# Last expert pass: results scattered straight to token order through an owner table in DRAM, replacing the gather back

A Trainium2 kernel in raw Bass, reviewed for correctness before it was run.

## The reference

~~~python
import numpy as np
import jax
import jax.numpy as jnp
def _softmax(x, axis=-1):
    return jax.nn.softmax(x, axis=axis)
def _gelu(x):
    return jax.nn.gelu(x, approximate=True)
def _silu(x):
    return jax.nn.silu(x)
def _sigmoid(x):
    return jax.nn.sigmoid(x)
def _layernorm(x, axis=-1, eps=1e-05):
    m = jnp.mean(x, axis=axis, keepdims=True)
    v = jnp.var(x, axis=axis, keepdims=True)
    return (x - m) / jnp.sqrt(v + eps)
def _scatter_add(tgt, idx, src, axis=0):
    return tgt.at[idx].add(src)
def _segment_sum(src, seg, n):
    return jax.ops.segment_sum(src, seg, n)
kernel_name = 'mk_seq_preln_d2_jaxref_r8_d94889'
def setup_inputs(seed: int=0):
    np.random.seed(seed)
    _w = jnp.asarray
    def _L0_attn_setup():
        import jax, jax.numpy as jnp
        import numpy as np
        B, T, D = (2, 512, 128)
        H, DK, DV, K = (16, 64, 128, 4)
        EPS = 1e-06
        def _causal_conv_silu(x, w):
            Kw = w.shape[1]
            xp = jnp.pad(x, ((0, 0), (Kw - 1, 0), (0, 0)))
            y = sum((w[:, j] * xp[:, j:j + x.shape[1], :] for j in range(Kw)))
            return jax.nn.silu(y)
        def _l2_norm(x, eps=EPS):
            n = jnp.sqrt(jnp.sum(x * x, axis=-1, keepdims=True))
            return x / jnp.maximum(n, eps)
        def _rms_norm(x, eps=EPS):
            x32 = x.astype(jnp.float32)
            ms = jnp.mean(x32 * x32, axis=-1, keepdims=True)
            return x32 * jax.lax.rsqrt(ms + eps)
        def _gdn_recurrence(q, k, v, alpha, beta):
            def step(S, inp):
                q_t, k_t, v_t, a_t, b_t = inp
                kS = jnp.einsum('bhd,bhdv->bhv', k_t, S)
                kkS = jnp.einsum('bhd,bhv->bhdv', k_t, kS)
                S = a_t[..., None, None] * (S - b_t[..., None, None] * kkS) + jnp.einsum('bhd,bhv->bhdv', k_t, v_t)
                o_t = jnp.einsum('bhdv,bhd->bhv', S, q_t)
                return (S, o_t)
            S0 = jnp.zeros((q.shape[0], H, DK, DV), dtype=jnp.float32)
            tm = lambda a: jnp.moveaxis(a, 1, 0)
            S, o = jax.lax.scan(step, S0, (tm(q), tm(k), tm(v), tm(alpha), tm(beta)))
            return (jnp.moveaxis(o, 0, 1), S)
        key = jax.random.key(seed)
        ks = jax.random.split(key, 13)
        s = lambda d: 1.0 / np.sqrt(d)
        inp = {'x': jax.random.normal(ks[0], (B, T, D), dtype=jnp.float32), 'Wq': jax.random.normal(ks[1], (H * DK, D), dtype=jnp.float32) * s(D), 'Wk': jax.random.normal(ks[2], (H * DK, D), dtype=jnp.float32) * s(D), 'Wv': jax.random.normal(ks[3], (H * DV, D), dtype=jnp.float32) * s(D), 'Wb': jax.random.normal(ks[4], (H, D), dtype=jnp.float32) * s(D), 'Wa': jax.random.normal(ks[5], (H, D), dtype=jnp.float32) * s(D), 'A_log': jax.random.normal(ks[6], (H,), dtype=jnp.float32) * 0.5, 'dt_bias': jax.random.normal(ks[7], (H,), dtype=jnp.float32) * 0.5, 'Wo': jax.random.normal(ks[8], (D, H * DV), dtype=jnp.float32) * s(H * DV), 'conv_q': jax.random.normal(ks[9], (H * DK, K), dtype=jnp.float32) * s(K), 'conv_k': jax.random.normal(ks[10], (H * DK, K), dtype=jnp.float32) * s(K), 'conv_v': jax.random.normal(ks[11], (H * DV, K), dtype=jnp.float32) * s(K)}
        return inp
    _L0_attn_in = _L0_attn_setup()
    def _L0_ffn_setup():
        import jax, jax.numpy as jnp
        import numpy as np
        key = jax.random.key(seed)
        kx, kw = jax.random.split(key)
        x = jax.random.normal(kx, (32, 512, 128), dtype=jnp.float32)
        weight = jax.random.normal(kw, (128, 128), dtype=jnp.float32) * 0.01
        return {'x': x, 'weight': weight}
    _L0_ffn_in = _L0_ffn_setup()
    def _L1_attn_setup():
        import jax, jax.numpy as jnp
        import numpy as np
        B, S, DIN, DIM = (1, 512, 128, 128)
        NH, NKV = (16, 4)
        HD = DIM // NH
        GS = NH // NKV
        key = jax.random.key(seed)
        ks = jax.random.split(key, 5)
        def w(k, shape, fan_in):
            return jax.random.normal(k, shape, jnp.float32) * fan_in ** (-0.5)
        return {'x': jax.random.normal(ks[0], (B, S, DIN), jnp.float32), 'wq': w(ks[1], (DIM, DIN), DIN), 'wk': w(ks[2], (NKV * HD, DIN), DIN), 'wv': w(ks[3], (NKV * HD, DIN), DIN), 'wo': w(ks[4], (DIM, DIM), DIM)}
    _L1_attn_in = _L1_attn_setup()
    def _L1_ffn_setup():
        import jax, jax.numpy as jnp
        import numpy as np
        B, L, D, E, K, DFF = (2, 256, 128, 8, 2, 512)
        key = jax.random.key(seed)
        kx, kr, kg, ku, kd = jax.random.split(key, 5)
        scale = 0.02
        return {'x': jax.random.normal(kx, (B, L, D), dtype=jnp.float32), 'Wr': jax.random.normal(kr, (E, D), dtype=jnp.float32) * scale, 'Wg': jax.random.normal(kg, (E, DFF, D), dtype=jnp.float32) * scale, 'Wu': jax.random.normal(ku, (E, DFF, D), dtype=jnp.float32) * scale, 'Wd': jax.random.normal(kd, (E, D, DFF), dtype=jnp.float32) * scale}
    _L1_ffn_in = _L1_ffn_setup()
    _d = {'L0_attn_x': _L0_attn_in['x'], 'L0_attn_Wq': _L0_attn_in['Wq'], 'L0_attn_Wk': _L0_attn_in['Wk'], 'L0_attn_Wv': _L0_attn_in['Wv'], 'L0_attn_Wb': _L0_attn_in['Wb'], 'L0_attn_Wa': _L0_attn_in['Wa'], 'L0_attn_A_log': _L0_attn_in['A_log'], 'L0_attn_dt_bias': _L0_attn_in['dt_bias'], 'L0_attn_Wo': _L0_attn_in['Wo'], 'L0_attn_conv_q': _L0_attn_in['conv_q'], 'L0_attn_conv_k': _L0_attn_in['conv_k'], 'L0_attn_conv_v': _L0_attn_in['conv_v'], 'L0_ffn_weight': _L0_ffn_in['weight'], 'L1_attn_wq': _L1_attn_in['wq'], 'L1_attn_wk': _L1_attn_in['wk'], 'L1_attn_wv': _L1_attn_in['wv'], 'L1_attn_wo': _L1_attn_in['wo'], 'L1_ffn_Wr': _L1_ffn_in['Wr'], 'L1_ffn_Wg': _L1_ffn_in['Wg'], 'L1_ffn_Wu': _L1_ffn_in['Wu'], 'L1_ffn_Wd': _L1_ffn_in['Wd']}
    _x0 = _d['L0_attn_x']
    _d['L0_attn_x'] = jax.random.normal(jax.random.fold_in(jax.random.key(seed), 1), (8, 256, 128), dtype=_x0.dtype)
    del _x0
    return _d
def reference(L0_attn_x, L0_attn_Wq, L0_attn_Wk, L0_attn_Wv, L0_attn_Wb, L0_attn_Wa, L0_attn_A_log, L0_attn_dt_bias, L0_attn_Wo, L0_attn_conv_q, L0_attn_conv_k, L0_attn_conv_v, L0_ffn_weight, L1_attn_wq, L1_attn_wk, L1_attn_wv, L1_attn_wo, L1_ffn_Wr, L1_ffn_Wg, L1_ffn_Wu, L1_ffn_Wd):
    def _L0_attn_ref(x, Wq, Wk, Wv, Wb, Wa, A_log, dt_bias, Wo, conv_q, conv_k, conv_v):
        import jax, jax.numpy as jnp
        import numpy as np
        B, T, D = (2, 512, 128)
        H, DK, DV, K = (16, 64, 128, 4)
        EPS = 1e-06
        def _causal_conv_silu(x, w):
            Kw = w.shape[1]
            xp = jnp.pad(x, ((0, 0), (Kw - 1, 0), (0, 0)))
            y = sum((w[:, j] * xp[:, j:j + x.shape[1], :] for j in range(Kw)))
            return jax.nn.silu(y)
        def _l2_norm(x, eps=EPS):
            n = jnp.sqrt(jnp.sum(x * x, axis=-1, keepdims=True))
            return x / jnp.maximum(n, eps)
        def _rms_norm(x, eps=EPS):
            x32 = x.astype(jnp.float32)
            ms = jnp.mean(x32 * x32, axis=-1, keepdims=True)
            return x32 * jax.lax.rsqrt(ms + eps)
        def _gdn_recurrence(q, k, v, alpha, beta):
            def step(S, inp):
                q_t, k_t, v_t, a_t, b_t = inp
                kS = jnp.einsum('bhd,bhdv->bhv', k_t, S)
                kkS = jnp.einsum('bhd,bhv->bhdv', k_t, kS)
                S = a_t[..., None, None] * (S - b_t[..., None, None] * kkS) + jnp.einsum('bhd,bhv->bhdv', k_t, v_t)
                o_t = jnp.einsum('bhdv,bhd->bhv', S, q_t)
                return (S, o_t)
            S0 = jnp.zeros((q.shape[0], H, DK, DV), dtype=jnp.float32)
            tm = lambda a: jnp.moveaxis(a, 1, 0)
            S, o = jax.lax.scan(step, S0, (tm(q), tm(k), tm(v), tm(alpha), tm(beta)))
            return (jnp.moveaxis(o, 0, 1), S)
        Bx, Tx = (x.shape[0], x.shape[1])
        q = _causal_conv_silu(x @ Wq.T, conv_q).reshape(Bx, Tx, H, DK)
        k = _causal_conv_silu(x @ Wk.T, conv_k).reshape(Bx, Tx, H, DK)
        v = _causal_conv_silu(x @ Wv.T, conv_v).reshape(Bx, Tx, H, DV)
        q = _l2_norm(q)
        k = _l2_norm(k)
        a_lin = (x @ Wa.T).astype(jnp.float32)
        alpha = jnp.exp(-jnp.exp(A_log) * jax.nn.softplus(a_lin + dt_bias))
        beta = 2.0 * jax.nn.sigmoid(x @ Wb.T)
        o, _S = _gdn_recurrence(q.astype(jnp.float32), k.astype(jnp.float32), v.astype(jnp.float32), alpha, beta)
        o = _rms_norm(o).astype(x.dtype).reshape(Bx, Tx, H * DV)
        return o @ Wo.T
    def _L0_ffn_ref(x, weight):
        import jax, jax.numpy as jnp
        import numpy as np
        b_weight = jnp.sign(weight)
        return jnp.einsum('bsi,oi->bso', x, b_weight)
    def _L1_attn_ref(x, wq, wk, wv, wo):
        import jax, jax.numpy as jnp
        import numpy as np
        B, S, DIN, DIM = (1, 512, 128, 128)
        NH, NKV = (16, 4)
        HD = DIM // NH
        GS = NH // NKV
        b, s, _ = x.shape
        q = (x @ wq.T).reshape(b, s, NKV, GS, HD)
        k = (x @ wk.T).reshape(b, s, NKV, HD)
        v = (x @ wv.T).reshape(b, s, NKV, HD)
        scale = jnp.asarray(HD ** 0.5, x.dtype)
        att = jnp.einsum('bsgmd,btgd->bgmst', q, k) / scale
        causal = jnp.triu(jnp.ones((s, s), bool), 1)
        att = jnp.where(causal, -jnp.inf, att)
        att = jax.nn.softmax(att, axis=-1)
        ctx = jnp.einsum('bgmst,btgd->bsgmd', att, v).reshape(b, s, DIM)
        return ctx @ wo.T
    def _L1_ffn_ref(x, Wr, Wg, Wu, Wd):
        import jax, jax.numpy as jnp
        import numpy as np
        B, L, D, E, K, DFF = (2, 256, 128, 8, 2, 512)
        Bb, Ll, Dd = x.shape
        T = Bb * Ll
        xt = x.reshape(T, Dd)
        logits = jnp.einsum('td,ed->te', xt, Wr)
        scores = jax.nn.softmax(logits, axis=-1)
        k_scores, k_ids = jax.lax.top_k(scores, K)
        eps = jnp.finfo(x.dtype).eps
        k_w = k_scores / (k_scores.sum(axis=-1, keepdims=True) + eps)
        combine = jnp.sum(jax.nn.one_hot(k_ids, E, dtype=x.dtype) * k_w[..., None], axis=1)
        g = jnp.einsum('td,efd->etf', xt, Wg)
        u = jnp.einsum('td,efd->etf', xt, Wu)
        h = jax.nn.relu(g) * u
        out_e = jnp.einsum('etf,edf->etd', h, Wd)
        out = jnp.einsum('te,etd->td', combine, out_e)
        return out.reshape(Bb, Ll, Dd)
    x = L0_attn_x
    x = x + _L0_attn_ref(_layernorm(x, axis=-1), L0_attn_Wq, L0_attn_Wk, L0_attn_Wv, L0_attn_Wb, L0_attn_Wa, L0_attn_A_log, L0_attn_dt_bias, L0_attn_Wo, L0_attn_conv_q, L0_attn_conv_k, L0_attn_conv_v)
    x = x + _L0_ffn_ref(_layernorm(x, axis=-1), L0_ffn_weight)
    x = x + _L1_attn_ref(_layernorm(x, axis=-1), L1_attn_wq, L1_attn_wk, L1_attn_wv, L1_attn_wo)
    x = x + _L1_ffn_ref(_layernorm(x, axis=-1), L1_ffn_Wr, L1_ffn_Wg, L1_ffn_Wu, L1_ffn_Wd)
    return x
_drawn_inputs = setup_inputs
def setup_inputs(seed=0):
    import zlib
    import numpy as np
    out = dict(_drawn_inputs(seed))
    spreads = {}
    factors = {'L1_attn_wq': 3.449,
     'L1_attn_wk': 3.567,
     'L1_ffn_Wr': 8.0,
     'L1_ffn_Wg': 8.0,
     'L1_ffn_Wu': 8.0,
     'L1_ffn_Wd': 8.0}
    for name, (base, spread) in spreads.items():
        noise = np.random.default_rng([zlib.crc32(name.encode()), seed]).standard_normal(out[name].shape)
        drawn = base * np.exp(spread * noise) if base else spread * noise
        out[name] = jnp.asarray(drawn.astype(out[name].dtype))
    for name, factor in factors.items():
        out[name] = (out[name] * factor).astype(out[name].dtype)
    return out
~~~

## The kernel before

This version passed the check below.

Parts that the change does not touch are left out, as marked.

~~~python
import concourse.bass as bass
from concourse import mybir
from contextlib import ExitStack
F32 = mybir.dt.float32
BF16 = mybir.dt.bfloat16
ALU = mybir.AluOpType
ACT = mybir.ActivationFunctionType
AX = mybir.AxisListType
NB, T, D = 8, 256, 128
H, DK, DV = 16, 64, 128
NE, DFF = 8, 512
NP = NB // 2
NT = 16
GH = 2
NG = H // GH
NJ = GH * 4
NN = NP * NG
RK = 10
LAG = 9
NTL = (4 * 128 * 2 + 127 * NE) // 128
NWT = 4
def flat(a):
    names = "abcde"[:len(a.shape) - 1]
    return a.rearrange("p " + " ".join(names) + " -> p (" + " ".join(names) + ")")
def program(nc, x_d, wqkv_d, conv_d, wab_d, gate_d, wo_d, sgn_d, awq_d, awk_d, awv_d, awo_d,
            wr_d, wall_d, acst_d, ident_d, bmask_d, emask_d, lmask_d, sel_d, reset_d, tri_d, amask_d, disp_d, out_d):
    with ExitStack() as ctx:
        def sb(name, shape, dt=F32):
            return ctx.enter_context(nc.sbuf_tensor(name, shape, dt))
        def sem(name):
            return ctx.enter_context(nc.semaphore(name))
        bank = [ctx.enter_context(nc.psum_tensor(f"bank{i}", [128, 512], F32)) for i in range(8)]
        X = sb("X", [128, NT, 128])
# ... lines 34 to 44 left out
        WQ = sb("WQ", [128, 6144])
        wqkv = WQ[:, 0:4096]
        wo = WQ[:, 4096:6144].rearrange("p (h d) -> p h d", h=H)
        SM = sb("SM", [128, 6405])
        gB, gE = SM[96:112, 3072:3584], SM[96:112, 3584:4096]
        gx, gl, gc, gn, reset = (SM[0:80, o:o + 512] for o in (3072, 3584, 4096, 4608, 5120))
        TT = SM[:, 5888:6400].rearrange("p (t m) -> p t m", t=16)
        CS = SM[:, 5632:5888].rearrange("p (q k h) -> p q k h", q=NP, k=4)
        gate = SM[0:80, 6400:6405]
        EX = SM[:, 0:3072].rearrange("p (i t) -> p i t", i=6)
        ahead = nc.dram_tensor("ahead", (NP, H, 2, 2, 256), F32, kind="Internal").ap()
        KQ = sb("KQ", [128, RK, 2, 2, 256])
        AMt = sb("AM", [128, 3, GH, 2, 768])
        YF = sb("YF", [128, NJ, 128])
        YP = sb("YP", [128, NJ, 64])
        XP = sb("XP", [128, NJ, 64])
        SU = sb("SU", [128, 1056])
        su3 = SU[:, :].rearrange("p (a x) -> p a x", a=2)
        sub = su3[:, :, 0:512].rearrange("p a (r t) -> p a r t", r=16)
        tmp = su3[:, :, 16:528].rearrange("p a (r t) -> p a r t", r=16)
        diag = SU[:, :].rearrange("p (r x) -> p r x", x=33)[:, :, 0]
        bmask = sb("bmask", [128, 64])
        idle = sb("idle", [128, 512], BF16)
        ones = sb("ones", [128, 32])
        ST = sb("ST", [128, 8, 32])
        scratch = nc.dram_tensor("scratch", (4, 12, 32, 32), F32, kind="Internal").ap()
        PP = sb("PP", [128, NJ, 64])
        Vt = sb("V", [128, 4, GH, 4, 128])
        U = sb("U", [128, GH, 4, 128])
        ky = sb("ky", [128, 2, 2, 259])
        vy = sb("vy", [128, 2, 2, 259])
        kc = sb("kc", [128, 2, 512])
        vc = sb("vc", [128, 2, 512])
        et = sb("et", [128, 2, 512])
        qb = sb("qb", [128, 2, 512])
        xT = sb("xnT", [128, 3, 512])
        xn = sb("xn", [128, 4, 128])
        st = sb("st", [128, 2, 40])
        RR = sb("RR", [128, 2, 4, GH])
        KQf = flat(KQ[:, :, :, :, :])
        WT = [KQf[:, 1536 * i:1536 * i + 1536] for i in range(NWT)]
        disp = KQf[:, 6144:6421]
        ahead_of, all_ones, kvs, pidx, kv128 = disp[:, 0:128], disp[:, 128:256], disp[:, 256:272], disp[:, 272:273], disp[:, 273:277]
        W2 = KQf[:, 8192:10240]
        sgn = sb("sgn", [128, 128])
        awq = W2[:, 0:1024].rearrange("p (x c) -> p x c", x=8)
        awk = W2[:, 1024:1280].rearrange("p (x c) -> p x c", x=2)
        awv, wr = W2[:, 1280:1312], W2[:, 1312:1320]
        tri = W2[:, 1320:1448].rearrange("p (t a b) -> p t a b", t=2, a=8)
        amask = W2[:, 1448:1512]
        amaskT = amask.bitcast(BF16)
        awo = W2[:, 1512:2024].rearrange("p (m n) -> p m n", m=4)
        XS = WQ[:, 0:128 * NTL].rearrange("p (k d) -> p k d", d=128)
        XE = WQ[:, 2048:2048 + 128 * NTL]
        YG = WQ[:, 4096:5120].rearrange("p (a t d) -> p a t d", a=2, t=4)
        R01 = WQ[:, 5120:5184].rearrange("p (a t e) -> p a t e", a=2, t=4)
        M01 = WQ[:, 5184:5248].rearrange("p (a t e) -> p a t e", a=2, t=4)
        SEL = WQ[:, 5248:5280].rearrange("p (t e) -> p t e", t=4)
        SL = WQ[:, 5280:5312].rearrange("p (t e) -> p t e", t=4)
        TL, ST8, EN = (WQ[:, o:o + 8] for o in (5312, 5320, 5328))
        SF = WQ[:, 5336:5344].rearrange("p (a t) -> p a t", a=2)
        EK = WQ[:, 5344:5344 + NTL]
        T84 = WQ[:, 5360:5392].rearrange("p (e k) -> p e k", e=8)
        T88 = WQ[:, 5392:5456].rearrange("p (a b) -> p a b", a=8)
        TK8 = WQ[:, 5456:5456 + 8 * NTL].rearrange("p (k e) -> p k e", e=8)
        WAB = WQ[:, 5672:5696].rearrange("p (q a t) -> p q a t", q=3, a=2)
        SLOT = WQ[:, 5648:5672].bitcast(mybir.dt.int32).rearrange("p (q a t) -> p q a t", q=3, a=2)
        ROW = WQ[:, 5616:5648].bitcast(mybir.dt.int32).rearrange("p (q k) -> p q k", q=2)
        xs = nc.dram_tensor("xs", (128 * NTL, 128), F32, kind="Internal").ap()
        ys = [nc.dram_tensor(f"ys{i}", (128 * NTL, 128), F32, kind="Internal").ap() for i in range(2)]
        AMf = flat(AMt[:, :, :, :, :])
        HB = [AMf[:, 4096 + i * 512:4608 + i * 512] for i in range(4)]
        YS = AMf[:, 6144:6144 + 128 * NTL].rearrange("p (k d) -> p k d", d=128)
        Vf, YFf, kyf, vyf = flat(Vt[:, :, :, :, :]), flat(YF[:, :, :]), flat(ky[:, :, :, :]), flat(vy[:, :, :, :])
        PT = [[AMf[:, i * 512:(i + 1) * 512] for i in range(8)], [Vf[:, i * 512:(i + 1) * 512] for i in range(8)]]
        MXP = [SM[:, o:o + 1024].bitcast(BF16).rearrange("p (c x m n) -> p c x m n", c=2, x=2, m=4) for o in (0, 1024)]
        QT = [SM[:, o:o + 1024].bitcast(BF16).rearrange("p (x m t) -> p x m t", x=2, m=4) for o in (2048, 3072)]
        KT = [SM[:, o:o + 256].bitcast(BF16).rearrange("p (x t) -> p x t", x=2) for o in (4096, 4352)]
        VZ = [SM[:, o:o + 256].rearrange("p (c g d) -> p c g d", c=2, g=4) for o in (4608, 4864)]
        kb = [SM[:, 5120:5632], SU[:, 0:512]]
        MXf = [SM[:, o:o + 32] for o in (5632, 5664)]
        MX = [m.rearrange("p (c x m g) -> p c x m g", c=2, x=2, m=4) for m in MXf]
        CT = [flat(U[:, :, :, :]).rearrange("p (c n) -> p c n", c=2), AMf[:, 8192:9216].rearrange("p (c n) -> p c n", c=2)]
        RC = [flat(YP[:, :, :]), YFf[:, 0:512]]
        ab = [[kc[:, i, :] for i in range(2)], [kyf[:, i * 512:i * 512 + 512] for i in range(2)]]
        yb = [[vc[:, i, :] for i in range(2)], [vyf[:, i * 512:i * 512 + 512] for i in range(2)]]
        RG = [et[:, 0, :], et[:, 1, :], qb[:, 0, :], qb[:, 1, :]]
        CMP = flat(XP[:, :, :])[:, 0:256].rearrange("p (t a b) -> p t a b", t=4, a=8)
        CM2 = flat(XP[:, :, :])[:, 256:512].rearrange("p (t a b) -> p t a b", t=4, a=8)
        LG = sb("LG", [128, 4, 8])
        SC = sb("SC", [128, 4, 8])
        S1 = sb("S1", [128, 4])
        CB = sb("CB", [128, 4, 8])
        (l_x, l_id, l_wq, l_cv, l_wgs, l_cm, l_rw) = (
            sem(f"l_{n}") for n in ("x", "id", "wq", "cv", "wgs", "cm", "rw"))
        l_aw, l_dp = sem("l_aw"), sem("l_dp")
        s_row, s_ring = sem("s_row"), [sem("s_ring0"), sem("s_ring1")]
        s_out = sem("s_out")
        s_set, s_zero, s_gexp = sem("s_set"), sem("s_zero"), sem("s_gexp")
        s_nst, s_nag, s_nvar, s_nrs, s_nxn, s_ntr, s_nxT = (
            sem(f"s_n{n}") for n in ("st", "ag", "var", "rs", "xn", "tr", "xT"))
        s_kproj, s_kcopy, s_ktap, s_kconv, s_ktanh, s_kfin, s_ksq, s_ksel = (
            sem(f"s_k{n}") for n in ("proj", "copy", "tap", "conv", "tanh", "fin", "sq", "sel"))
        s_vproj, s_vcopy, s_vtap, s_vconv, s_vtanh, s_vfin, s_vtr, s_vV = (
            sem(f"s_v{n}") for n in ("proj", "copy", "tap", "conv", "tanh", "fin", "tr", "V"))
# ... lines 150 to 164 left out
        s_sb, s_rc = sem("s_sb"), [sem("s_rc0"), sem("s_rc1")]
        s_z, s_sc, s_xl, s_xm, s_xp, s_xc, s_yc, s_yd, s_yg = (sem(f"s_{n}") for n in ("z", "sc", "xl", "xm", "xp", "xc", "yc", "yd", "yg"))
        s_wt = [sem(f"s_wt{i}") for i in range(NWT)]
        s_g, s_u, s_rg, s_h, s_dn, s_xe = (sem(f"s_{n}") for n in ("g", "u", "rg", "h", "dn", "xe"))
        def ct_of(t):
# ... lines 170 to 194 left out
        ALL = slice(0, 128)
        NORMS = [(a, p, 4 * p, 4, xT[:, p % 3, :]) for a, p in
# ... lines 197 to 202 left out
        NI = {(a, i): k for k, (a, i, _, _, _) in enumerate(NORMS)}
        GAP = {}
# ... lines 205 to 219 left out
        GROUPS = [(g, c) for g in range(4) for c in range(2)]
        BSTEPS = [(0, g, 0) for g in range(4)] + [(1, g, m0) for g in range(4) for m0 in (0, 2)]
        STEPS = [("kv", 0)] + [("q", r) for r in range(4)] + [("rest", 0)] + [("max", k) for k in range(12)]
        STEPS += [("rest", 1)] + [("turn", k) for k in range(4)] + [("exp", a) for a in range(6)] + [("sum", 0), ("exp", 6), ("pv", 0)]
        STEPS += [("exp", a) for a in range(7, 12)] + [("sum", 1), ("pv", 1), ("fin", 0)]
        DSTEPS = [(0, g, 0) for g in range(4)] + [(1, g, t) for g in range(4) for t in range(2)]
        SH, NA = 8, 40
        ITEMS = {}
        NORM_EX = {NA * (p + 1) + 11: ("ex", p) for p in range(NP)}
        BEHIND = {"router": (1, 1), "shares": (3, 2), "ranks": (4, 3), "best": (5, 4), "count": (7, 5), "places": (8, 6),
                  "rows": (9, 7), "mixture": (10, 8), "turn0": (27, 19), "turn1": (27, 25),
                  "turn2": (27, 33), "turn3": (27, 41), "tiles": (28, 20), "total": (88, 52)}
        AT = {kind: {NA * (p + 1) + 11 + BEHIND[kind][p == NP - 1]: p for p in range(NP)} for kind in BEHIND}
# ... lines 233 to 235 left out
        NIT = max(AT["total"]) + 1
        def behind(it, kind):
            return AT[kind][it] if it in AT[kind] else None
        NORM_AT = {NA * q + 33: ("at", q + 1) for q in range(NP - 1)}
        MORE = {NN + LAG: (0, 8), NN + LAG + 1: (8, 10), NN + LAG + 2: (18, 8)}
        DRAIN = 26
# ... lines 242 to 277 left out
        NS_SET = 9
        ND = 32
        NSU = 29
# ... lines 281 to 283 left out
        def _(e):
# ... lines 285 to 311 left out
                                ahead[p, h:h + 1, :, :, 128:256].rearrange("o b k t -> o (b k) t").to_broadcast([128, 4, 128])).then_inc(s_ring[i // 4], 16)
            def blocks(n):
                e.wait_ge(s_am, 6 * n + 6)
                if n:
                    e.wait_ge(s_bi, 64 * n)
                for a in range(4):
                    e.dma_start(scratch[a].rearrange("m r t -> r m t"),
                                N4(n)[32 * a:32 * a + 32, :, :, 32 * a:32 * a + 32].rearrange("r m c t -> r (m c) t")).then_inc(s_bo[a], 16)
                if n:
                    e.wait_ge(s_tt, n)
                for a in range(4):
                    e.wait_ge(s_bo[a], 16 * n + 16)
                    e.dma_start(SU[32 * a:32 * a + 8, 0:1024], scratch[a].rearrange("(m c) r t -> m c (r t)", c=3)[:, 0:2, :]).then_inc(s_bi, 16)
            def weights():
                e.wait_ge(s_gk, 3 * (NN - 2))
                for dst, src in ((flat(awq), awq_d), (flat(awk), awk_d), (awv, awv_d), (wr, wr_d), (flat(tri), tri_d), (amask, amask_d),
                                 (flat(awo), awo_d)):
                    e.dma_start(dst, src).then_inc(l_aw, 16)
            lengths(0)
            for i in range(6):
                spread(0, i)
            e.wait_ge(s_set, NS_SET - 1)
            for k in range(0, NTL, 2):
                m = min(2, NTL - k)
                e.dma_start(xs.rearrange("(p r) d -> p r d", p=128)[:, k:k + m, :],
                            idle[:, 0:256 * m].bitcast(F32).rearrange("p (r d) -> p r d", d=128)).then_inc(s_z, 16)
            for n in range(NN):
                if n + 1 < NN:
                    if (n + 1) % NG == 0: lengths((n + 1) // NG)
                    for i in range(6):
                        spread(n + 1, i)
                blocks(n)
                if n == NN - 3: weights()
            e.wait_ge(s_gk, 3 * NN)
            e.dma_start(disp, disp_d).then_inc(l_dp, 16)
            def rows_in(p):
                e.wait_ge(s_sc, 128 * p + 128)
                e.wait_ge(s_xp, 4 * p)
                for b in range(4):
                    w = min(4, NTL - 4 * b)
                    e.dma_start(XS[:, 4 * b:4 * b + w, :],
                                xs[512 * b:512 * b + 128 * w, :].rearrange("(k s) d -> s k d", s=128)).then_inc(s_xm if b else s_xl, 16)
            def result(p, k):
                e.wait_ge(s_yc, NTL * p + k + 1)
                if k == 0 and p >= 2:
                    e.wait_ge(s_yg, 128 * (p - 1))
                e.dma_start(ys[p % 2][128 * k:128 * k + 128, :], YS[:, k, :]).then_inc(s_yd, 16)
            def put(p):
                for k in range(4):
                    t = 4 * p + k
                    e.wait_ge(s_xe, 8 * p + 4 + k + 1)
                    e.dma_start(out_d[t // 2, (t % 2) * 128:(t % 2) * 128 + 128, :], X[:, t, :]).then_inc(s_out, 16)
            rows_in(0)
            for p in range(NP):
                for k in range(NTL):
                    if p + 1 < NP and k == 12: rows_in(p + 1)
                    result(p, k)
                    if 0 < p < NP - 1 and k == 12: put(p - 1)
            put(NP - 2)
            put(NP - 1)
            e.wait_ge(s_out, 16 * NT)
        @block.tensor
        def _(e):
            def norm(key, b, free, value):
                i = NI[key]
                _, _, _, w, _ = NORMS[i]
                e.wait_ge(s_nxn, i + 1)
                if i != 1:
                    e.wait_ge(free, value)
                if i:
                    e.wait_ge(s_nxT, i)
                for k in range(w):
                    ins = e.transpose(b[:, k * 128:(k + 1) * 128], xn[:, k, :], ident[:, :])
                ins.then_inc(s_ntr, 1)
            def gap_wait(s):
                p = gap(s, "gates")
                if p is not None:
                    e.wait_ge(s_gd, 7 * p + 2)
                key = gap(s, "norm")
                if key is not None:
                    e.wait_ge(s_nxT, NI[key] + 1)
                p = gap(s, "signed")
                if p is not None:
                    e.wait_ge(s_sgx, p + 1)
                p = gap(s, "sources")
                if p is not None:
                    e.wait_ge(s_cs, p + 1)
            def kproj(t):
                p, g = t // 16, t // 2 - LAG - 1
                if t % 16 == 0:
                    e.wait_ge(s_nxT, NI["l0", p] + 1)
                if t >= NK0:
                    if t % 2:
                        e.wait_ge(s_vtap, 2 * g + 2)
                    else:
# ... lines 407 to 530 left out
            def solve1(n):
                V = Vt[:, n % 4]
# ... lines 533 to 541 left out
            def solve2(n):
                AM = AMt[:, n % 3]
# ... lines 544 to 548 left out
            def solve3(n):
                V = Vt[:, n % 4]
# ... lines 551 to 555 left out
            def out(n, hh):
                AM = AMt[:, n % 3]
# ... lines 558 to 738 left out
            def places(p):
                if p == 0:
                    e.wait_ge(l_dp, 16)
                e.wait_ge(s_rd, ND * p + 11)
                e.wait_ge(*free5(("places", p)))
# ... lines 744 to 750 left out
            def turn(p, b):
# ... lines 752 to 760 left out
                elif b == 1:
                    e.wait_ge(s_xm, 48 * p + 48)
                    if p == NP - 1:
                        e.wait_ge(*read5(("places", p)))
# ... lines 765 to 769 left out
            def gate_mm(p, k):
                f = NTL * p + k
                if k % 4 == 0 and (k == 0 or p == NP - 1):
                    e.wait_ge(s_xc, 4 * p + (k // 4 + 1 if p == NP - 1 else 4))
                e.wait_ge(s_wt[f % NWT], 16 * (f // NWT) + 16)
                if f >= 2:
                    e.wait_ge(s_rg, f - 1)
                for jj in range(4):
                    ins = e.matmul(bank[f % 2][:, jj * 128:jj * 128 + 128], WT[f % NWT][:, jj * 128:jj * 128 + 128],
                                   XE[:, 128 * k:128 * k + 128], start=True, stop=True)
                ins.then_inc(s_g, 1)
            def up_mm(p, k):
# ... lines 782 to 784 left out
                for jj in range(4):
                    ins = e.matmul(bank[2 + f % 2][:, jj * 128:jj * 128 + 128], WT[f % NWT][:, 512 + jj * 128:640 + jj * 128],
                                   XE[:, 128 * k:128 * k + 128], start=True, stop=True)
                ins.then_inc(s_u, 1)
            def down_mm(p, k, part):
                f = NTL * p + k
                if part[0] == 0:
                    if f:
                        e.wait_ge(s_yc, f)
                    else:
                        e.wait_ge(s_sgx, NP)
                    e.wait_ge(s_h, f + 1)
                for jj in part:
                    ins = e.matmul(bank[4][:, (f % 4) * 128:(f % 4) * 128 + 128], HB[f % 4][:, jj * 128:jj * 128 + 128],
                                   WT[f % NWT][:, 1024 + jj * 128:1152 + jj * 128], start=jj == 0, stop=jj == 3)
                if part[-1] == 3:
                    ins.then_inc(s_dn, 1)
# ... lines 802 to 901 left out
        def _(e):
            def norm(key):
                i = NI[key]
                _, _, _, w, home = NORMS[i]
                e.wait_ge(s_ntr, i + 1)
                b = bank[0] if i != 1 and i <= NI["at", 0] else bank[5]
                return e.activation(home[:, 0:w * 128], b[:, 0:w * 128], ACT.Copy).then_inc(s_nxT, 1)
            def kcopy(t):
                e.wait_ge(s_kproj, t + 1)
# ... lines 911 to 1079 left out
            def ycopy(p, k):
                f = NTL * p + k
                e.wait_ge(s_dn, f + 1)
                if p:
                    e.wait_ge(s_yd, 16 * NTL * p)
                e.activation(YS[:, k, :], bank[4][:, (f % 4) * 128:(f % 4) * 128 + 128], ACT.Copy).then_inc(s_yc, 1)
            def expert(p, n):
                k = n // 2
# ... lines 1088 to 1167 left out
        def _(e):
# ... lines 1169 to 1191 left out
            def norm2(key):
# ... lines 1193 to 1199 left out
                if key[0] == "at" and key[1] >= 2:
                    e.wait_ge(s_sc, 128 * (key[1] - 1))
                if key == ("ex", NP - 1):
                    e.wait_ge(s_sc, 128 * (NP - 1))
                for k in range(w):
                    ins = e.tensor_scalar(xn[:, k, :], X[:, t0 + k, :], mv[:, k, 0:1], rs[:, k, 0:1], ALU.subtract, ALU.mult)
# ... lines 1206 to 1266 left out
            def am(n, i):
                q = 6 * n + i
                part, hh = i // 2, i % 2
                AM = AMt[:, n % 3]
# ... lines 1271 to 1308 left out
            def solve2(n):
                V = Vt[:, n % 4]
# ... lines 1311 to 1463 left out
            def shares(p):
                a = ND * p
                C = CB[:, :, :]
# ... lines 1467 to 1473 left out
                other = SC[:, :, :].unsqueeze(2).to_broadcast([128, 4, 8, 8])
                own = SC[:, :, :].unsqueeze(3).to_broadcast([128, 4, 8, 8])
                e.tensor_tensor(CMP, other, own, ALU.is_ge)
                e.tensor_tensor(CM2, other, own, ALU.is_gt).then_inc(s_rd, 1)
            def ranks(p):
                a = ND * p
# ... lines 1480 to 1509 left out
            def rows(p):
# ... lines 1511 to 1515 left out
                e.wait_ge(s_rd, a + 19)
                e.tensor_copy(SLOT[:, p % 3], SF).then_inc(s_rd, 1)
                e.tensor_tensor(TK8, EN.unsqueeze(1).to_broadcast([128, NTL, 8]),
                                kvs[:, 0:NTL].unsqueeze(2).to_broadcast([128, NTL, 8]), ALU.is_le).then_inc(s_rd, 1)
                e.wait_ge(s_rd, a + 21)
                e.tensor_reduce(EK, TK8, AX.X, ALU.add).then_inc(s_rd, 1)
                e.wait_ge(s_rd, a + 22)
                e.tensor_scalar(EK, EK, NE - 1.0, 128.0, ALU.min, ALU.mult).then_inc(s_rd, 1)
                e.wait_ge(s_rd, a + 23)
                e.tensor_scalar(EK, EK, pidx, None, ALU.add).then_inc(s_rd, 1)
                e.wait_ge(s_rd, a + 24)
                e.tensor_copy(ROW[:, p % 2, 0:NTL], EK).then_inc(s_rd, 1)
            def mixture(p):
                a, C = ND * p, CB[:, :, :]
                e.wait_ge(s_rd, a + 11)
                e.tensor_tensor(C, SEL, SC[:, :, :], ALU.mult).then_inc(s_rd, 1)
                e.wait_ge(s_rd, a + 26)
                e.tensor_reduce(S1[:, :], C, AX.X, ALU.add).then_inc(s_rd, 1)
                e.wait_ge(s_rd, a + 27)
                e.tensor_scalar(S1[:, :], S1[:, :], 1.1920928955078125e-07, None, ALU.add).then_inc(s_rd, 1)
                e.wait_ge(s_rd, a + 28)
                e.reciprocal(S1[:, :], S1[:, :]).then_inc(s_rd, 1)
                e.wait_ge(s_rd, a + 29)
                e.tensor_tensor(C, C, S1[:, :].unsqueeze(2).to_broadcast([128, 4, 8]), ALU.mult).then_inc(s_rd, 1)
                e.wait_ge(s_rd, a + 30)
                e.tensor_tensor(M01, R01, C.unsqueeze(1).to_broadcast([128, 2, 4, 8]), ALU.mult).then_inc(s_rd, 1)
                e.wait_ge(s_rd, a + 31)
                e.tensor_reduce(WAB[:, p % 3], M01, AX.X, ALU.add).then_inc(s_rd, 1)
            def turn(p, b):
                w = 128 * min(4, NTL - 4 * b)
                e.wait_ge(s_xp, 4 * p + b + 1)
                e.tensor_copy(XE[:, 512 * b:512 * b + w], bank_turn(p, b)[:, 0:w]).then_inc(s_xc, 1)
            def hidden(p, k):
                f = NTL * p + k
                e.wait_ge(s_rg, f + 1)
                e.wait_ge(s_u, f + 1)
                if f >= 4:
                    e.wait_ge(s_dn, f - 3)
                e.tensor_tensor(HB[f % 4], bank[2 + f % 2][:, :], RG[f % 4], ALU.mult).then_inc(s_h, 1)
            def total(p):
                e.wait_ge(s_yg, 128 * p + 128)
                for a in range(2):
                    for k in range(4):
                        if a:
                            e.wait_ge(s_xe, 8 * p + k + 1)
                        t = 4 * p + k
                        e.scalar_tensor_tensor(X[:, t, :], YG[:, a, k, :], WAB[:, p % 3, a, k:k + 1], X[:, t, :],
                                               ALU.mult, ALU.add).then_inc(s_xe, 1)
            def iteration(it):
                if it + 3 in NORM_EX:
                    p = NORM_EX[it + 3][1]
                    for ch in range(2):
                        e.wait_ge(*read5(("fin", 2 * p + ch, 0)))
                    norm(("ex", p))
                if it + 1 in NORM_EX:
                    norm2(NORM_EX[it + 1])
                if it + 5 in NORM_AT:
                    norm(NORM_AT[it + 5])
                if it + 2 in NORM_AT:
                    norm2(NORM_AT[it + 2])
                att(0, it)
                for kind, step_of in (("router", router), ("shares", shares), ("ranks", ranks), ("best", best),
                                      ("places", places), ("rows", rows), ("mixture", mixture)):
                    if behind(it, kind) is not None:
                        step_of(behind(it, kind))
                for b in range(2, 4):
                    if behind(it, f"turn{b}") is not None:
                        turn(behind(it, f"turn{b}"), b)
                if it in ITEMS and ITEMS[it][1] % 2 and ITEMS[it][1] < 2 * NTL:
                    hidden(ITEMS[it][0], ITEMS[it][1] // 2)
                att(1, it)
                if behind(it, "total") is not None:
                    total(behind(it, "total"))
            def more(s, k):
                first, n = MORE[s] if s in MORE else (0, 0)
                if k < n:
                    iteration(first + k)
            e.wait_ge(l_cm, 80)
            STEP_AT = {3: (0,), 4: (1,), 5: (2,), 6: (3,), 7: (4,)}
# ... lines 1595 to 1657 left out
        def _(e):
# ... lines 1659 to 1683 left out
                                    sub[:, :, k:k + 1, k + 1:16].to_broadcast([128, 2, k, 15 - k]), ALU.mult).then_inc(s_su, 1)
                    c += 1
                    e.wait_ge(s_su, c)
                    e.tensor_tensor(sub[:, :, 0:k, k + 1:16], sub[:, :, 0:k, k + 1:16], tmp[:, :, 0:k, 0:15 - k],
                                    ALU.subtract).then_inc(s_su, 1)
            def masks(n):
                em = emask[:, :].rearrange("p (k t) -> p k t", k=2)
                for i in range(6):
                    e.wait_ge(s_ring[i // 4], (64 if i < 4 else 32) * (n + 1))
                    if i < 4:
                        x = EX[:, i, :].rearrange("p (k t) -> p k t", k=2)[:, :, 0:128]
                        e.tensor_tensor(x, x, em, ALU.add).then_inc(s_mk, 1)
                    else:
                        x = EX[:, i, :].rearrange("p (b k t) -> p b k t", b=2, k=2)
                        e.tensor_tensor(x, x, em.unsqueeze(1).to_broadcast([128, 2, 2, 128]), ALU.add).then_inc(s_mk, 1)
            norm(("l0", 1))
            masks(0)
            for s in range(LAG, NN + LAG + 3):
                g, w = s - LAG, s - LAG - 3
                if gap(s + 1, "norm") is not None:
                    norm(gap(s + 1, "norm"))
                if w >= 0:
                    e.wait_ge(s_r1, w + 1)
                    if w:
                        e.wait_ge(s_x, 8 * w)
                    e.tensor_tensor(RR[:, 1, :, :], RR[:, 0, :, :], nh[:, :].rearrange("p (t h) -> p t h", t=4), ALU.pow).then_inc(s_r2, 1)
                if g == NN - 1:
                    e.wait_ge(s_exp, 6 * NN)
                    e.memset(SM[:, 0:2048], 0.0).then_inc(s_one, 1)
                    e.memset(SM[:, 4608:5120], 0.0).then_inc(s_one, 1)
                if g + 1 < NN: masks(g + 1)
                if g < NN: substitute(g)
            e.wait_ge(s_r2, NN)
            def scatter(p, tokens):
                e.wait_ge(s_rd, ND * p + 20)
                e.wait_ge(s_z, 16 * ((NTL + 1) // 2))
                e.wait_ge(s_xl, 16 * p)
                e.wait_ge(s_xm, 48 * p)
                for t in tokens:
                    for a in range(2):
                        e.indirect_dma_start(out=xs, out_offset=bass.IndirectOffsetOnAxis(ap=SLOT[:, p % 3, a, t:t + 1], axis=0),
                                             in_=xn[:, t, :], in_offset=None).then_inc(s_sc, 16)
            def weights(p, tiles):
                e.wait_ge(s_rd, ND * p + 25)
                for k in tiles:
                    f = NTL * p + k
                    if f >= NWT:
                        e.wait_ge(s_dn, f - NWT + 1)
                    else:
                        e.wait_ge(s_gk, 3 * NN)
                    e.indirect_dma_start(out=WT[f % NWT], out_offset=None, in_=wall_d,
                                         in_offset=bass.IndirectOffsetOnAxis(ap=ROW[:, p % 2, k:k + 1], axis=0)).then_inc(s_wt[f % NWT], 16)
            def back(p, parts):
                e.wait_ge(s_yd, 16 * NTL * (p + 1))
                if p:
                    e.wait_ge(s_xe, 8 * p)
                for part in parts:
                    a, t = part // 4, part % 4
                    e.indirect_dma_start(out=YG[:, a, t, :], out_offset=None, in_=ys[p % 2],
                                         in_offset=bass.IndirectOffsetOnAxis(ap=SLOT[:, p % 3, a, t:t + 1], axis=0)).then_inc(s_yg, 16)
            for key in (("sg", NP - 1), ("at", 1)):
                norm(key)
            norm(("ex", 0))
            scatter(0, range(4))
            weights(0, range(1))
            for p in range(NP):
                weights(p, range(1, NWT))
                if p + 2 < NP: norm(("at", p + 2))
                for k in range(NWT, 12):
                    if k == 7 and p + 1 < NP: norm(("ex", p + 1))
                    weights(p, [k])
                    if p: back(p - 1, [k - NWT])
                weights(p, [12])
                if p + 1 < NP: scatter(p + 1, [0])
                weights(p, [13])
                if p + 1 < NP: scatter(p + 1, [1])
                if p == NP - 2: scatter(p + 1, [2])
                weights(p, [14])
                if p < NP - 2:
                    scatter(p + 1, [2])
                    weights(p + 1, [0])
                    scatter(p + 1, [3])
                elif p == NP - 2:
                    scatter(p + 1, [3])
                    weights(p + 1, [0])
            back(NP - 1, range(8))
def kernel(**inputs):
    import numpy as np
    import concourse.bacc as _bacc
    from concourse import mybir as _mybir
    from concourse.bass_utils import run_bass_kernel_spmd as _run
    i = {k: np.asarray(v) for k, v in inputs.items()}
    c = np.ascontiguousarray
    f4 = np.float32
    r = np.arange(128)
    arrays = {
        "x": i["L0_attn_x"],
        "wqkv": np.concatenate([i["L0_attn_Wq"].T, i["L0_attn_Wk"].T, i["L0_attn_Wv"].T], axis=1),
        "conv": np.concatenate([i["L0_attn_conv_q"], i["L0_attn_conv_k"], i["L0_attn_conv_v"]]).reshape(32, 128, 4).transpose(1, 0, 2),
        "wo": i["L0_attn_Wo"].T.reshape(16, 128, 128).transpose(1, 0, 2),
        "sgn": i["L0_ffn_weight"].T,
        "awq": i["L1_attn_wq"].T.reshape(128, 2, 2, 4, 8).transpose(0, 1, 3, 2, 4).reshape(128, 128),
        "awk": i["L1_attn_wk"].T,
        "awv": i["L1_attn_wv"].T,
        "wr": i["L1_ffn_Wr"].T,
        "wall": np.concatenate([i["L1_ffn_Wg"].transpose(0, 2, 1), i["L1_ffn_Wu"].transpose(0, 2, 1),
                                i["L1_ffn_Wd"].transpose(0, 2, 1).reshape(8, 4, 128, 128).transpose(0, 2, 1, 3).reshape(8, 128, 512)],
                               axis=2).reshape(1024, 1536),
    }
    s, t = r[:, None], r[None, :]
    lm = np.zeros((128, 6, 64), f4)
    for lv in range(6):
        m = 1 << lv
        a, b = (s % 64) // m, t[:, :64] // m
        lm[:, lv, :] = (a % 2 == 1) & (b == a - 1)
    lm[:, 0, :] = (s % 2 == 0) & (t[:, :64] == s % 64 + 1)
    sel = (np.arange(30)[None, :] - 14 == s // 64).astype(f4)
    wab = np.zeros((128, 96), f4)
    gate = np.zeros((80, 3), f4)
    for o, sign in ((0, 1), (32, -1), (64, -1)):
        wab[:, o:o + 16] = i["L0_attn_Wa"].T
        gate[o:o + 16] = np.stack([i["L0_attn_A_log"], i["L0_attn_dt_bias"], np.full(16, sign, f4)], axis=1)
    wab[:, 80:96] = i["L0_attn_Wb"].T
    reset = np.ones((80, 512), f4)
    reset[:, ::256] = 0
    e = np.arange(8)
    tri = np.stack([e[None, :] < e[:, None], e[None, :] > e[:, None]]).astype(f4)
    part = np.array([[0, 0, 1, 0, 2, 1], [0, 1, 0, 2, 0, 1]])
    acst = np.zeros((128, 5), f4)
    for k in range(96):
        row = 64 * (k // 48) + k % 48
        for side in range(2):
            j = part[side, k % 48 // 8]
            acst[row, 2 * side:2 * side + 2] = [-1.0 * (j >= 1), -1.0 * (j >= 2)]
    acst[[48, 49, 50, 112, 113, 114], 4] = 1
    arrays |= {
        "acst": acst,
        "ident": np.eye(128, dtype=f4),
        "bmask": -(s % 64 // 16 == t[:, :64] // 16).astype(f4),
        "emask": np.concatenate([np.where(t <= s, f4(-1e30), f4(0)), np.where(t < s, f4(-1e30), f4(0))], axis=1),
        "lmask": lm,
        "sel": sel,
        "wab": wab,
        "gate": gate,
        "reset": reset,
        "disp": np.concatenate([s < t, np.ones((128, 128)), np.broadcast_to(np.arange(16), (128, 16)), s,
                                np.broadcast_to(128 * np.arange(4), (128, 4))], axis=1).astype(f4),
        "tri": np.broadcast_to(tri, (128, 2, 8, 8)).reshape(128, 128),
    }
    for k in ("awq", "awk"):
        w = np.zeros((128, arrays[k].shape[1] // 8, 64), f4)
        w[:, :, :48] = np.tile(arrays[k].reshape(128, -1, 8), (1, 1, 6))
        arrays[k] = w.reshape(128, -1)
    w = np.zeros((4, 32, 4, 128), f4)
    w[:, :8] = i["L1_attn_wo"].T.reshape(4, 4, 8, 128).transpose(0, 2, 1, 3)
    arrays["awo"] = w.reshape(128, 512)
    bits = (np.where(s < t, f4(-1e30), f4(0)).view(np.uint32) >> 16).astype(np.uint16)
    arrays["amask"] = c(bits).view(np.float32)
    order = ("x", "wqkv", "conv", "wab", "gate", "wo", "sgn", "awq", "awk", "awv", "awo", "wr", "wall", "acst", "ident",
             "bmask", "emask", "lmask", "sel", "reset", "tri", "amask", "disp")
    arrays = {k: arrays[k] for k in order}
    nc = _bacc.Bacc("TRN2", target_bir_lowering=False, num_devices=1)
    arrays = {f"in_{k}_dram": c(v) for k, v in arrays.items()}
    args = [nc.dram_tensor(k, v.shape, _mybir.dt.from_np(v.dtype), kind="ExternalInput").ap() for k, v in arrays.items()]
    out = nc.dram_tensor("out_0_dram", (NB, T, D), _mybir.dt.float32, kind="ExternalOutput").ap()
    program(nc, *args, out)
    res = _run(nc, [arrays], core_ids=[0])
    return res.results[0]["out_0_dram"]
~~~

## The change

For the last of the four passes, the change removes the trip in which expert results go to `ys` and are gathered back with eight indirect DMAs at the end of the kernel. `owners()` scatters each token's index into the table `di` at its slot. Sync loads the table as `DI`, and `home(k)` then scatters every finished tile of `YS` into `yt` in token order while later tiles still compute. Two plain loads bring `yt` into `YG`. Unused slots keep a spare row above 1024, so no two rows collide.

~~~diff
--- before.py
+++ after.py
@@ -82,10 +82,11 @@
         st = sb("st", [128, 2, 40])
         RR = sb("RR", [128, 2, 4, GH])
         KQf = flat(KQ[:, :, :, :, :])
         WT = [KQf[:, 1536 * i:1536 * i + 1536] for i in range(NWT)]
-        disp = KQf[:, 6144:6421]
+        disp = KQf[:, 6144:6429 + NTL]
         ahead_of, all_ones, kvs, pidx, kv128 = disp[:, 0:128], disp[:, 128:256], disp[:, 256:272], disp[:, 272:273], disp[:, 273:277]
+        own, spare = (disp[:, a:b].bitcast(mybir.dt.int32) for a, b in ((277, 285), (285, 285 + NTL)))
         W2 = KQf[:, 8192:10240]
         sgn = sb("sgn", [128, 128])
         awq = W2[:, 0:1024].rearrange("p (x c) -> p x c", x=8)
         awk = W2[:, 1024:1280].rearrange("p (x c) -> p x c", x=2)
@@ -110,8 +111,11 @@
         WAB = WQ[:, 5672:5696].rearrange("p (q a t) -> p q a t", q=3, a=2)
         SLOT = WQ[:, 5648:5672].bitcast(mybir.dt.int32).rearrange("p (q a t) -> p q a t", q=3, a=2)
         ROW = WQ[:, 5616:5648].bitcast(mybir.dt.int32).rearrange("p (q k) -> p q k", q=2)
         xs = nc.dram_tensor("xs", (128 * NTL, 128), F32, kind="Internal").ap()
+        DI = WQ[:, 5696:5696 + NTL].bitcast(mybir.dt.int32)
+        di = nc.dram_tensor("di", (128 * NTL, 1), mybir.dt.int32, kind="Internal").ap()
+        yt = nc.dram_tensor("yt", (1024 + 128 * NTL, 128), F32, kind="Internal").ap()
         ys = [nc.dram_tensor(f"ys{i}", (128 * NTL, 128), F32, kind="Internal").ap() for i in range(2)]
         AMf = flat(AMt[:, :, :, :, :])
         HB = [AMf[:, 4096 + i * 512:4608 + i * 512] for i in range(4)]
         YS = AMf[:, 6144:6144 + 128 * NTL].rearrange("p (k d) -> p k d", d=128)
@@ -343,8 +347,10 @@
                 blocks(n)
                 if n == NN - 3: weights()
             e.wait_ge(s_gk, 3 * NN)
             e.dma_start(disp, disp_d).then_inc(l_dp, 16)
+            e.wait_ge(l_dp, 16)
+            e.dma_start(di.rearrange("(p r) o -> p (r o)", p=128), spare).then_inc(s_z, 16)
             def rows_in(p):
                 e.wait_ge(s_sc, 128 * p + 128)
                 e.wait_ge(s_xp, 4 * p)
                 for b in range(4):
@@ -361,14 +367,19 @@
                     t = 4 * p + k
                     e.wait_ge(s_xe, 8 * p + 4 + k + 1)
                     e.dma_start(out_d[t // 2, (t % 2) * 128:(t % 2) * 128 + 128, :], X[:, t, :]).then_inc(s_out, 16)
             rows_in(0)
-            for p in range(NP):
+            for p in range(NP - 1):
                 for k in range(NTL):
-                    if p + 1 < NP and k == 12: rows_in(p + 1)
+                    if k == 12: rows_in(p + 1)
                     result(p, k)
-                    if 0 < p < NP - 1 and k == 12: put(p - 1)
+                    if p and k == 12: put(p - 1)
+            e.wait_ge(s_sc, 128 * NP + 128)
+            e.dma_start(DI, di.rearrange("(k s) o -> s (k o)", s=128), allow_slow_non_contiguous=True).then_inc(s_xm, 16)
             put(NP - 2)
+            e.wait_ge(s_yd, 16 * NTL * NP)
+            for a in range(2):
+                e.dma_start(YG[:, a], yt[512 * a:512 * a + 512, :].rearrange("(t s) d -> s t d", s=128)).then_inc(s_yg, 16)
             put(NP - 1)
             e.wait_ge(s_out, 16 * NT)
         @block.tensor
         def _(e):
@@ -1552,9 +1563,9 @@
                 if f >= 4:
                     e.wait_ge(s_dn, f - 3)
                 e.tensor_tensor(HB[f % 4], bank[2 + f % 2][:, :], RG[f % 4], ALU.mult).then_inc(s_h, 1)
             def total(p):
-                e.wait_ge(s_yg, 128 * p + 128)
+                e.wait_ge(s_yg, 128 * p + (128 if p < NP - 1 else 32))
                 for a in range(2):
                     for k in range(4):
                         if a:
                             e.wait_ge(s_xe, 8 * p + k + 1)
@@ -1715,9 +1726,9 @@
                 if g < NN: substitute(g)
             e.wait_ge(s_r2, NN)
             def scatter(p, tokens):
                 e.wait_ge(s_rd, ND * p + 20)
-                e.wait_ge(s_z, 16 * ((NTL + 1) // 2))
+                e.wait_ge(s_z, 16 * ((NTL + 1) // 2) + 16)
                 e.wait_ge(s_xl, 16 * p)
                 e.wait_ge(s_xm, 48 * p)
                 for t in tokens:
                     for a in range(2):
@@ -1732,8 +1743,18 @@
                     else:
                         e.wait_ge(s_gk, 3 * NN)
                     e.indirect_dma_start(out=WT[f % NWT], out_offset=None, in_=wall_d,
                                          in_offset=bass.IndirectOffsetOnAxis(ap=ROW[:, p % 2, k:k + 1], axis=0)).then_inc(s_wt[f % NWT], 16)
+            def owners():
+                for t in range(4):
+                    for a in range(2):
+                        e.indirect_dma_start(out=di, out_offset=bass.IndirectOffsetOnAxis(ap=SLOT[:, (NP - 1) % 3, a, t:t + 1], axis=0),
+                                             in_=own[:, 4 * a + t:4 * a + t + 1], in_offset=None).then_inc(s_sc, 16)
+            def home(k):
+                e.wait_ge(s_yc, NTL * (NP - 1) + k + 1)
+                e.wait_ge(s_xm, 48 * NP + 16)
+                e.indirect_dma_start(out=yt, out_offset=bass.IndirectOffsetOnAxis(ap=DI[:, k:k + 1], axis=0),
+                                     in_=YS[:, k, :], in_offset=None).then_inc(s_yd, 16)
             def back(p, parts):
                 e.wait_ge(s_yd, 16 * NTL * (p + 1))
                 if p:
                     e.wait_ge(s_xe, 8 * p)
@@ -1747,16 +1768,20 @@
             scatter(0, range(4))
             weights(0, range(1))
             for p in range(NP):
                 weights(p, range(1, NWT))
+                if p == NP - 1: owners()
                 if p + 2 < NP: norm(("at", p + 2))
                 for k in range(NWT, 12):
                     if k == 7 and p + 1 < NP: norm(("ex", p + 1))
                     weights(p, [k])
                     if p: back(p - 1, [k - NWT])
+                    if p == NP - 1: home(k - NWT)
                 weights(p, [12])
+                if p == NP - 1: home(8)
                 if p + 1 < NP: scatter(p + 1, [0])
                 weights(p, [13])
+                if p == NP - 1: home(9)
                 if p + 1 < NP: scatter(p + 1, [1])
                 if p == NP - 2: scatter(p + 1, [2])
                 weights(p, [14])
                 if p < NP - 2:
@@ -1765,9 +1790,11 @@
                     scatter(p + 1, [3])
                 elif p == NP - 2:
                     scatter(p + 1, [3])
                     weights(p + 1, [0])
-            back(NP - 1, range(8))
+                else:
+                    for k in range(10, NTL):
+                        home(k)
 def kernel(**inputs):
     import numpy as np
     import concourse.bacc as _bacc
     from concourse import mybir as _mybir
@@ -1826,9 +1853,11 @@
         "wab": wab,
         "gate": gate,
         "reset": reset,
         "disp": np.concatenate([s < t, np.ones((128, 128)), np.broadcast_to(np.arange(16), (128, 16)), s,
-                                np.broadcast_to(128 * np.arange(4), (128, 4))], axis=1).astype(f4),
+                                np.broadcast_to(128 * np.arange(4), (128, 4)),
+                                (s + 128 * np.arange(8)).astype(np.int32).view(f4),
+                                (1024 + NTL * s + np.arange(NTL)).astype(np.int32).view(f4)], axis=1).astype(f4),
         "tri": np.broadcast_to(tri, (128, 2, 8, 8)).reshape(128, 128),
     }
     for k in ("awq", "awk"):
         w = np.zeros((128, arrays[k].shape[1] // 8, 64), f4)
~~~

## The check

The check is the build for the chip, then a run in the instruction-level simulator with its race detector on. The run must end, and the outputs must be finite and agree with the reference within bounds. The ways it can end:

A. it passes
B. a data race: two accesses to the same memory (SBUF, PSUM or DRAM) that nothing orders, a PSUM bank conflict among them
C. a semaphore race: a wait that different increments can meet, or an increment or clear that is not ordered with a wait and can change what the wait sees
D. deadlock or hang: instructions wait on each other for ever, whether the build finds the cycle, the simulator stops, or the run times out
E. NaN or inf turns up in an output or on the way
F. wrong values: finite, but they differ from the reference by more than the check allows
G. a read of memory that was never written or still holds another tile's data, or an access out of bounds
H. the build refuses the kernel: no space, an operand or instruction that the hardware rules do not allow, or a check of the builder such as low-precision accumulation
I. the chip stops the program with an error

## The review, before the run

Sizes. `NTL` = (1024+1016)//128 = 15. `disp` is 300 columns wide, and the host array has 128+128+16+1+4+8+15 = 300. It ends at column 6444 of `KQf`, below `W2` at 8192. `DI` takes `WQ` columns 5696 to 5711, next to the end of `WAB`. The old `wo` data there is dead by then. Safe.

Indices. `spare` gives slot row 15p+r the value 1024+15p+r, and `di` is written as `(p r)`, so they match. `own[:, 4*a+t]` holds s+128(4a+t), and `YG[:, a]` reads `yt[512*a:...]` as `(t s) d`, so they match. `DI[s,k]` is `di[128k+s]`, the row order of `YS[:, k, :]`. The largest index is 2943 of 2944 rows. All 1024 rows that are read have been written. Safe.

Host bits. The integers viewed as float32 are subnormals that go through float64 and back. That is exact unless flush-to-zero is on. Small risk.

Build. In `"(k s) o -> s (k o)"`, k has stride 128 and o has size 1. A strict merge rule could refuse it. The 4-byte indirect rows are also new. Small risk.

`s_z`: eight zeroing DMAs plus `di` make 144, which is what `scatter` waits for. Sync waited on `l_dp` before it wrote `di`, so `own` is loaded too. Safe.

`s_yd`: `home(0)` follows `back(2, [0])`, which has waited for 720. Fifteen homes bring it to 960, which sync awaits before reading `yt`. `ycopy` of the last pass also waits for 720. The totals are right.

`s_yg`: three gathers make 384 and two loads make 416, which equals 128·3+32. `put(NP - 2)` waits for `total(2)` to finish before the loads overwrite `YG`. The totals and the order of the loads after `total(2)` are right.

Progress. `home(k-4)` sits behind `weights(3, [k])` and needs only tiles whose weights were already issued. `DI` needs only `owners()`, and `put(2)` needs `back(2)`. No cycle found.

`s_sc`: the scatters total 512 and the owners bring it to 640. `rows_in(3)` waits for 512, and `owners()` has no wait of its own on `s_xl`. Its order comes only from `weights(3, [3])`, which needs `s_dn` ≥ 45. That holds only if TensorE's `turn(3, 0)` precedes the last `down_mm` of pass 2. Both fall near iteration 190 and the order within it is not shown. Doubtful.

`s_xm` deserves the least trust. `rows_in(3)` adds 48 through three DMAs, from 144 to 192. TensorE's `turn(3, 1)` waits with `e.wait_ge(s_xm, 48*p + 48)`, that is 192. The new `DI` load also adds 16 to `s_xm`. Sync issues it after `s_yc` ≥ 45 and `s_sc` ≥ 640, and never waits for its own three row loads.

`owners()` depends on `s_dn` ≥ 45, the end of pass 2. Pass 2 tiles begin at iteration 131+28 = 159 and end before 191, where pass 3 tiles begin. `turn1` of pass 3 is at 171+25 = 196. So nothing up to the `DI` load has observed `s_xm` at 192.

Two row loads plus `DI` also make 192. Issuing on the same queue does not help: the Trainium skill ("DMA: Bandwidth & Descriptors") says completion is not FIFO per issuing engine and that a shared semaphore can be filled by a later DMA.

In practice the row loads should land first, because eight indirect DMAs lie between. No semaphore guarantees it, however. The older code respects this: `s_xl` is split from `s_xm`, `s_bo` has four members and `s_wt` one per buffer. Each `scatter` also waits for the previous `s_xm` total before it adds to `s_sc`.

Chances: A 0.23, B 0.05, C 0.57, D 0.02, E 0.01, F 0.04, G 0.02, H 0.05, I 0.01.

Forecast: C

## The result

The version failed with a semaphore race.

~~~text
SemaphoreRace: Pool (I-21160) increments semaphore 238:s_sc from 512 to 528 and is not ordered after SP (I-1071)'s wait for it >= 512, which can be met by Pool (I-21136) (incremented it to 496), Pool (I-21139) (incremented it to 512) and also by Pool (I-21139) (incremented it to 512) and this update: on hardware the wait may pass after either.
~~~

## Why

**Which trip is which.** The four `scatter` passes issue 8 indirect DMAs each, and each adds 16 to `s_sc`. Pass p therefore ends at 128·p + 128, and pass 3 ends at 512.

SP's wait for 512 is in `rows_in(3)`: `e.wait_ge(s_sc, 128 * p + 128)`. The increments to 496 and 512 are the two DMAs of the last call, `scatter(p + 1, [3])` with p = 2. The increment from 512 to 528 is the 33rd, which is the first DMA of the new `owners()`, for t = 0 and a = 0.

**Why the tool objects.** The semaphore of a DMA rises in parts, one per DMA engine. From 480, the 32 counts SP needs may come from the two DMAs of the last scatter call, I-21136 and I-21139. They may also come from I-21139 and the first `owners()` DMA. That is the pair of alternatives in the message. In the second case SP loads `xs` before I-21136 has landed.

In the run reported, the value was already 512 when the update came. The objection is to the missing order, not to a wrong value seen.

**Why nothing orders the two.** Before the change, every batch of increments to `s_sc` after the first was held back by `e.wait_ge(s_xl, 16 * p)` in `scatter`. In the lines shown `s_xl` rises only through the first load of `rows_in`, which SP issues after its `s_sc` wait. So `scatter(p)` could not touch `s_sc` until SP had passed the wait of pass p − 1. No batch followed `rows_in(3)`, so that wait needed no guard.

The change adds a fifth batch on the same semaphore, and `owners()` contains no wait. Ahead of it in Pool's program is `weights(p, range(1, NWT))`. Its last trip has f = 48 and needs `s_dn` ≥ 45. That says TensorE finished pass 2. In the lines shown it does not say that SP passed `rows_in(3)`: `ycopy` of pass 2 needs only `s_yd` ≥ 480, which pass 1 supplies. The tool's "not ordered after" confirms that no left-out line closes the gap.

**Repair.** No repair is shown. The smallest one, not run, goes at the head of `owners()`:

`e.wait_ge(s_xl, 16 * NP)`

In the lines shown only the four `rows_in` calls add to `s_xl`, so 64 can be met only by all four. The fourth is issued after SP's wait for 512. This would order the reported pair and not merely silence the check. In the lines shown it makes no cycle, since `rows_in(3)` needs pass 2 results and scatters that Pool has already issued. A separate semaphore for `owners()`, if the kernel has one left to allocate, with SP waiting for 128 on it before the `DI` load, would also cure it (not run).

**What has nothing to do with it.** The table layout (`disp`, `own`, `spare`), the extra 16 on `s_z`, the row arithmetic of `yt`, and the new totals on `s_yd` and `s_yg` play no part in this message.

**What is not settled.** The `DI` load adds 16 to `s_xm`, on which `turn(3, 1)` waits for 192 while three row loads bring it there. In the lines shown nothing orders that addition after TensorE's wait, and the repair above does not change that. The report names only the `s_sc` pair, so whether a second race of this kind follows is not known. Giving the `DI` load a semaphore of its own, if the kernel has one left to allocate, and making `home` wait on that, would remove the question (not run). The values and the indirect DMAs of 4-byte rows are not settled either.

## On a chip

It could do harm: the Trainium skill's page "DMA: Bandwidth & Descriptors" says that two DMAs in flight on one semaphore can fill a wait early and that stale data was read on trn2 that way. Here SP could load rows of `xs` that the last scatter had not yet written, giving wrong values in the last pass. The code probably makes the window small, since Pool issues that scatter just after the weights of the last tile of pass 2 and must then see `s_dn` ≥ 45 before `owners()`, but no chip run is shown.

## The review in hindsight

The forecast was right, and the review described the fault the tool named. The step that matches the report is in the `s_sc` paragraph: "`owners()` has no wait of its own on `s_xl`. Its order comes only from `weights(3, [3])`, which needs `s_dn` ≥ 45." It also said that this would hold only if `turn(3, 0)` came before the last `down_mm` of pass 2, and that the order was not shown.

The flaw is in the ranking. It left this place at "Doubtful" and wrote that "`s_xm` deserves the least trust". The `s_xm` argument is of the same kind and remains open, but it is not what the tool reported.

The shown code gave reason to put `s_sc` first. It is the semaphore that every `scatter` guards with `e.wait_ge(s_xl, 16 * p)`, and the new batch drops that guard. It is also reached earlier, since the `DI` load waits for `owners()` to finish. The review cited the `scatter` wait on `s_xm` as evidence for the `s_xm` argument, although both that wait and the one on `s_xl` also protect SP's wait on `s_sc`.

## What to carry to other kernels

When a change adds a batch of DMA increments to an existing semaphore, list every earlier wait on it and find, for each, the wait that proves, before the new batch is issued, that the waiter has passed or, for a `>=` wait, that all the increments it counts have landed. The last wait of a loop often has no such guard, because nothing used to follow it. A higher final threshold does not protect a lower one: a DMA's 16 counts arrive in parts, so parts of two DMAs can meet it together. Candidates for a repair are the guard of the existing producers, with its threshold raised to cover the last waiter, or a separate semaphore for the new batch; check either one against every wait on the list.
